# A change to a kernel

A Trainium2 kernel in raw Bass. Each change is traced through the code before it is run; then its result is given, and at the end why.

## The inputs

From the reference program:

~~~python
kernel_name = 'mk_metaformer_d1_conv_nchw2048_r4_ada68d'
_drawn_inputs = setup_inputs
def setup_inputs(seed: int=0):
    np.random.seed(seed)
    _w = jnp.asarray
    def _rec_inputs():
        import jax
        import jax.numpy as jnp
        _gk = jax.random.key(seed)
        x = -7.109e-05 + 0.9999 * jax.random.normal(jax.random.fold_in(_gk, 1), (8, 512, 16, 16), jnp.float32)
        return x
    x = _rec_inputs()
    def _L0_conv_setup():
        import jax, jax.numpy as jnp
        import numpy as np
        BN_EPS = 1e-05
        key = jax.random.key(seed)
        k1, k2 = jax.random.split(key)
        B, C, H, W = (8, 512, 16, 16)
        x = jax.random.normal(k1, (B, C, H, W), dtype=jnp.float32)
        cfc_w = jax.random.normal(k2, (C, 3), dtype=jnp.float32) * 0.1
        bn_w = jnp.ones((C,), dtype=jnp.float32)
        bn_b = jnp.zeros((C,), dtype=jnp.float32)
        return {'x': x, 'cfc_w': cfc_w, 'bn_w': bn_w, 'bn_b': bn_b}
    _L0_conv_all = _L0_conv_setup()
    _L0_conv_in = {k: v for k, v in _L0_conv_all.items() if k in ('cfc_w', 'bn_w', 'bn_b')}
    del _L0_conv_all
    def _L0_ffn_setup():
        import jax, jax.numpy as jnp
        import numpy as np
        def _glu(x, wg, wu, wd):
            return jax.nn.silu(x @ wg) * (x @ wu) @ wd
        key = jax.random.key(seed)
        ks = jax.random.split(key, 8)
        B, S, H, I, E = (4, 512, 512, 512, 8)
        s = 0.02
        return {'hidden_states': jax.random.normal(ks[0], (B, S, H), jnp.float32), 'router_w': jax.random.normal(ks[1], (E, H), jnp.float32) * s, 'w1': jax.random.normal(ks[2], (E, H, I), jnp.float32) * s, 'v1': jax.random.normal(ks[3], (E, H, I), jnp.float32) * s, 'w2': jax.random.normal(ks[4], (E, I, H), jnp.float32) * s, 'shared_gate': jax.random.normal(ks[5], (I, H), jnp.float32) * s, 'shared_up': jax.random.normal(ks[6], (I, H), jnp.float32) * s, 'shared_down': jax.random.normal(ks[7], (H, I), jnp.float32) * s}
    _L0_ffn_all = _L0_ffn_setup()
    _L0_ffn_in = {k: v for k, v in _L0_ffn_all.items() if k in ('router_w', 'w1', 'v1', 'w2', 'shared_gate', 'shared_up', 'shared_down')}
    del _L0_ffn_all
    return {'x': x, 'L0_conv_cfc_w': _L0_conv_in['cfc_w'], 'L0_conv_bn_w': _L0_conv_in['bn_w'], 'L0_conv_bn_b': _L0_conv_in['bn_b'], 'L0_ffn_router_w': _L0_ffn_in['router_w'], 'L0_ffn_w1': _L0_ffn_in['w1'], 'L0_ffn_v1': _L0_ffn_in['v1'], 'L0_ffn_w2': _L0_ffn_in['w2'], 'L0_ffn_shared_gate': _L0_ffn_in['shared_gate'], 'L0_ffn_shared_up': _L0_ffn_in['shared_up'], 'L0_ffn_shared_down': _L0_ffn_in['shared_down']}
def setup_inputs(seed=0):
    import zlib
    import numpy as np
    out = dict(_drawn_inputs(seed))
    spreads = {'L0_conv_bn_w': (1.0, 0.6), 'L0_conv_bn_b': (0.0, 0.522)}
    factors = {'L0_ffn_router_w': 2.829, 'L0_ffn_w1': 2.685}
    for name, (base, spread) in spreads.items():
        noise = np.random.default_rng([zlib.crc32(name.encode()), seed]).standard_normal(out[name].shape)
        drawn = base * np.exp(spread * noise) if base else spread * noise
        out[name] = jnp.asarray(drawn.astype(out[name].dtype))
    for name, factor in factors.items():
        out[name] = (out[name] * factor).astype(out[name].dtype)
    return out
~~~

## The kernel

This version passes the check below. Parts that the changes do not touch are left out, as marked.

~~~python
from contextlib import ExitStack
import concourse.bass as bass
from concourse import mybir
F32 = mybir.dt.float32
F32R = mybir.dt.float32r
BF16 = mybir.dt.bfloat16
I32 = mybir.dt.int32
U32 = mybir.dt.uint32
ALU = mybir.AluOpType
ACT = mybir.ActivationFunctionType
AX_X = mybir.AxisListType.X
ds = bass.ds
P = 128
# ... lines 14 to 16 left out
BIG = 2.0 ** 100
MEAN, STD, MAX = range(3)
GATE, UP, DOWN = range(3)
HI, LO = range(2)
RING = 4
SEARCH_FROM, SEARCH_TO = -24.0, 24.0
# ... lines 23 to 28 stand in the diff
FLAG_COL, COLS = 12, 16
def program(nc, B, x_tok, conv_par, router, weights, xn_d, z_d, out):
    T, C = x_tok.shape
    TPB = T // B
    NT = T // P
    KC = C // P
    E = router.shape[1] // KC
# ... lines 36 to 44 stand in the diff
        def ps(name, shape, dt=F32):
            return ctx.enter_context(nc.psum_tensor(name, shape, dt))
        def sem(name):
            return ctx.enter_context(nc.semaphore(name))
        x_sb = sb("x_sb", [P, NT, C])
        w_parts = sb("w_parts", [P, 2, 3, 2, KC, C], F32R)
        w_raw = sb("w_raw", [P, 3, KC, C])
        xT = sb("xT", [P, RING, 2, KC, P], F32R)
        tiles = sb("tiles", [P, RING, C])
        hidden = sb("hidden", [P, 2, C])
        hT = sb("hT", [P, 2, 2, KC, P], F32R)
        diag = sb("diag", [P, 2, C], F32R)
        scratch = sb("scratch", [P, 2176])
        xg = tiles
        zg = x_sb[:, 0:RING, :]
        ident = sb("ident", [P, P])
        ones = sb("ones", [P, P])
# ... lines 62 to 69 stand in the diff
        pidx = sb("pidx", [P, 2])
        tile_start = sb("tile_start", [P, NT])
# ... lines 72 to 79 stand in the diff
        bn_parts = sb("bn_parts", [P, 4, 6])
        tok_mv = sb("tok_mv", [P, NT, 2])
        tok_rstd = sb("tok_rstd", [P, NT])
        tok_shift = sb("tok_shift", [P, NT])
# ... lines 84 to 98 stand in the diff
        slotinfo = sb("slotinfo", [P, 3, NB])
        tokidx = sb("tokidx", [P, NB], U32)
        scatidx = sb("scatidx", [P, NB], U32)
        rtmp = tiles[:, :, :].rearrange("p a c -> p (a c)")
        tab = scratch[0:1, 1024:1024 + (NB + 1) * COLS].bitcast(I32).rearrange("p (b c) -> p b c", c=COLS)
        GU = ps("GU", [P, 4, C])
        th = ps("th", [P, C])
        tx = ps("tx", [P, C])
        yb = ps("yb", [P, C])
        mb = ps("mb", [P, C])
        x_in = [sem(f"x_in{b}") for b in range(B)]
        conv_in = sem("conv_in")
        router_in = sem("router_in")
        w_in = [sem(f"w_in{k}") for k in range(3)]
        whi = sem("whi")
        wlo = sem("wlo")
        dve_own = sem("dve_own")
        pool_own = sem("pool_own")
        iotas = sem("iotas")
        consts = sem("consts")
# ... lines 119 to 121 left out
        aT_ready = sem("aT_ready")
        bank_measured = sem("bank_measured")
# ... lines 124 to 139 stand in the diff
        diag_ready = sem("diag_ready")
        gates_spread = sem("gates_spread")
# ... lines 142 to 150 left out
        xn_out = [sem(f"xn_out{u}") for u in range(RING)]
        tx_done = sem("tx_done")
# ... lines 153 to 175 left out
        slots_ready = sem("slots_ready")
        tables = sem("tables")
        RANKS, COUNTS = slice(0, NT * E), slice(NT * E, NT * E + E)
        SLOTS = slice(COUNTS.stop, COUNTS.stop + FIELDS * NB)
        block = ctx.enter_context(nc.Block())
        def gu(parity, which):
            return GU[:, 2 * parity + which, :]
        def wset(q, k, part, kc):
            if isinstance(q, int):
                return w_parts[:, q, k, part, kc, :]
            return w_parts[:, ds(q, 1), k, part, kc, :].rearrange("p a c -> p (a c)")
        def tile_of(buf, t):
            if isinstance(t, int):
                return buf[:, t, :]
            return buf[:, ds(t, 1), :].rearrange("p a c -> p (a c)")
        def chosen_flat():
            at = 2 * NT * E + 2 * NT
            return rtmp[:, at:at + NT * E // 2].bitcast(BF16)
# ... lines 194 to 220 left out
        def _(sp):
            def load_w(q, k):
                src = weights[q, k] if isinstance(q, int) else weights[ds(q, 1), k, :, :].rearrange("a p n -> (a p) n")
                sp.dma_start(w_raw[:, k, :, :].rearrange("p k c -> p (k c)"), src).then_inc(w_in[k], 16)
            xv = x_tok.rearrange("(b t p) c -> b p t c", p=P, t=2)
            for b in range(B):
                sp.dma_start(x_sb[:, 2 * b:2 * b + 2, :], xv[b]).then_inc(x_in[b], 16)
            sp.dma_start(conv[:, :], conv_par).then_inc(conv_in, 16)
            sp.dma_start(router_w[:, :, :], router.rearrange("p (k e) -> p k e", k=KC)).then_inc(router_in, 16)
            for k in range(3):
                load_w(0, k)
            for k in range(3):
                sp.wait_ge(wlo, k + 1)
                load_w(1, k)
            def store_xn(t, u):
                sp.wait_ge(xn_ready, t + 1)
                sp.dma_start(xn_d[ds(t * P, P), :], tiles[:, u, :]).then_inc(xn_out[u], 16)
            def store_z(t):
                sp.wait_ge(y_used, t + 1)
# ... lines 240 to 246 stand in the diff
            for k in range(3):
                if k == DOWN:
                    for t in range(NT - RING, NT - 1):
                        store_z(t)
                sp.wait_ge(wlo, 3 + k + 1)
                load_w(2, k)
            store_z(NT - 1)
            with sp.Fori(3, NSETS) as q:
                for k in range(3):
                    sp.wait_ge(wlo, q * 3 + (k - 2))
                    load_w(q, k)
        @block.gpsimd
        def _(pool):
            n_own = [0]
            def own(ins):
                n_own[0] += 1
                ins.then_inc(pool_own, 1)
                pool.wait_ge(pool_own, n_own[0])
            pool.iota(iota_i[:, :], pattern=[[1, P]], base=0, channel_multiplier=0).then_inc(iotas, 1)
            pool.iota(pidx_i[:, :], pattern=[[0, 2]], base=0, channel_multiplier=1).then_inc(iotas, 1)
            pool.memset(powers[:, 0, :], -0.5).then_inc(consts, 1)
            pool.memset(powers[:, 1, :], 0.5).then_inc(consts, 1)
            pool.memset(powers[:, 2, :], -1.0).then_inc(consts, 1)
# ... lines 270 to 293 stand in the diff
                r, m = tok_rstd[:, 2 * b:2 * b + 2], tok_shift[:, 2 * b:2 * b + 2]
                pool.tensor_scalar(m, tok_mv[:, 2 * b:2 * b + 2, 0], -1.0, None, ALU.mult).then_inc(pool_own, 1)
                n_own[0] += 1
                own(pool.tensor_scalar(r, tok_mv[:, 2 * b:2 * b + 2, 1], LN_C_EPS, None, ALU.add))
                own(pool.tensor_tensor(r, r, powers[:, 0, 0:2], ALU.pow))
                pool.tensor_tensor(m, m, r, ALU.mult).then_inc(rstd_a, 1)
            def channel_std(b):
                pool.wait_ge(squares, 2 * (b + 1))
                own(pool.tensor_scalar(z[:, b, 2:4], z[:, b, 2:4], 1.0 / (TPB - 1), None, ALU.mult))
                pool.wait_ge(bank_measured, 2 * b + 1)
                own(pool.tensor_scalar(z[:, b, 0:2], stats[:, b, 0:2, STD], float(TPB) / (TPB - 1), None, ALU.mult))
                pool.tensor_tensor(stats[:, b, :, STD], z[:, b, :], powers[:, 1, 0:KC], ALU.pow).then_inc(std_done, 1)
            for b in range(B):
                token_rstd(b)
                if b >= 2:
                    channel_std(b - 2)
# ... lines 310 to 320 stand in the diff
                if not (isinstance(b, int) and b == 0):
                    pool.wait_ge(gates_spread, b * 2 + (part - 1))
                src = parts[:, b, :] if isinstance(b, int) else parts[:, ds(b, 1), :].rearrange("p a k -> p (a k)")
                pool.tensor_tensor(diag[:, part, :].rearrange("p (k c) -> p k c", k=KC),
                                   ident[:, :].unsqueeze(1).to_broadcast([P, KC, P]),
                                   src.unsqueeze(2).to_broadcast([P, KC, P]), ALU.mult).then_inc(diag_ready, 1)
            def rstd_tile(t, u):
                pool.wait_ge(stats_b, t + 1)
                r = x1_rstd[:, u:u + 1]
                pool.tensor_tensor(r, x1_mv[:, u, 1:2], eps[:, 0:1], ALU.add).then_inc(x1_eps, 1)
# ... lines 331 to 335 left out
            spread_diag(1, HI)
            spread_diag(1, LO)
            rstd_tile(0, 0)
            rstd_tile(1, 1)
            spread_diag(2, HI)
# ... lines 341 to 347 stand in the diff
                        for part in (HI, LO):
                            spread_diag(j * 2 + (3 + u // 2), part)
            split_lo(1, GATE)
# ... lines 351 to 368 left out
            for u in range(RING):
                pool.wait_ge(xn_out[u], 16 * (NT // RING))
            pool.wait_ge(tx_done, NT)
# ... lines 372 to 380 left out
            def fetch_x(b):
                pool.wait_ge(tx_done, NT + b - RING + 1)
# ... lines 383 to 406 left out
        def _(act):
            def split_hi(raw, hi):
                act.activation(hi, raw, ACT.Copy).then_inc(whi, 1)
            act.wait_ge(consts, N_CONSTS)
            act.activation(warm[:, 0:1], eps[:, 0:1], ACT.Sigmoid).then_inc(warmed, 1)
            def token_norm(b):
# ... lines 413 to 415 left out
                for t in (2 * b, 2 * b + 1):
                    act.activation(tiles[:, t % RING, :], x_sb[:, t, :], ACT.Identity, bias=tok_shift[:, t:t + 1],
                                   scale=tok_rstd[:, t:t + 1]).then_inc(a_ready, 1)
            def channel_squares(b):
                aT = GU[:, 2 * (b % 2) + 1, :].rearrange("p (k t) -> p k t", t=TPB)
                junk = scratch[:, P:P + 8 * TPB].rearrange("p (a i k t) -> p a i k t", a=2, i=2, k=2)
# ... lines 422 to 424 left out
                for k in range(2):
                    act.activation(junk[:, b % 2, 0, k, :], aT[:, k, :], ACT.Copy, scale=-1.0 / TPB,
                                   accum_out=neg_mean[:, b, k:k + 1]).then_inc(means, 1)
                act.wait_ge(means, 2 * (b + 1))
                for k in range(2):
                    act.activation(junk[:, b % 2, 1, k, :], aT[:, k, :], ACT.Square, bias=neg_mean[:, b, k:k + 1],
                                   accum_out=z[:, b, 2 + k:3 + k]).then_inc(squares, 1)
            token_norm(0)
            token_norm(1)
            for b in range(B):
# ... lines 435 to 465 stand in the diff
                act.wait_ge(tx_done, n + 1)
                act.activation(xT[:, slot, HI, :, :], tx[:, :].rearrange("p (k t) -> p k t", k=KC), ACT.Copy).then_inc(xhi, 1)
            def silu_gate(n, parity):
                act.wait_ge(g_done, n + 1)
                act.activation(hidden[:, parity, :], gu(parity, GATE), ACT.Silu).then_inc(silu, 1)
            def h_hi(n, parity):
                act.wait_ge(th_done, n + 1)
                act.activation(hT[:, parity, HI, :, :], th[:, :].rearrange("p (k t) -> p k t", k=KC), ACT.Copy).then_inc(hhi, 1)
            norm_a(0, 0)
            norm_a(1, 1)
            norm_a(2, 2)
            norm_a(3, 3)
            act.activation(warm[:, 1:2], eps[:, 0:1], ACT.Silu).then_inc(warmed, 1)
            x_hi(0, 0)
            x_hi(1, 1)
# ... lines 481 to 493 stand in the diff
            x_hi(NT, 0)
            h_hi(NT - 1, 1)
            silu_gate(NT, 0)
            x_hi(NT + 1, 1)
            for k in (GATE, UP):
                act.wait_ge(w_in[k], 16 * 3)
                act.wait_ge(u_done, NT)
                split_hi(w_raw[:, k, :, :], w_parts[:, 0, k, HI, :, :])
            def next_set(entries):
                other, first, loaded, _, *due = entries
                for k in range(3):
                    with act.If(due[k] > 0):
                        act.wait_ge(w_in[k], loaded)
                        act.wait_ge(y_done if k == DOWN else u_done, first + NT)
                        split_hi(w_raw[:, k, :, :], w_parts[:, ds(other, 1), k, HI, :, :].rearrange("p a k c -> p (a k) c"))
            def step(b, u, j, base):
# ... lines 510 to 514 left out
            def last(b, u, j, base):
# ... lines 516 to 520 left out
        def _(dve):
            n_own = [0]
            def note(ins):
                n_own[0] += 1
                ins.then_inc(dve_own, 1)
            def settle():
                dve.wait_ge(dve_own, n_own[0])
            def own(ins):
                note(ins)
                settle()
            dve.wait_ge(iotas, 2)
            dve.tensor_scalar(pidx_i[:, 1:2], pidx_i[:, 1:2], TPART - 1, None, ALU.bitwise_and).then_inc(dve_own, 1)
            n_own[0] += 1
            own(dve.tensor_copy(iota_f[:, :], iota_i[:, :]))
            own(dve.tensor_copy(pidx[:, :], pidx_i[:, :]))
# ... lines 536 to 547 stand in the diff
                    dve.wait_ge(x_in[tokens], 16)
                    for h in range(2):
                        note(dve.bn_stats(bn_parts[:, h, :], x_sb[:, 2 * tokens + h, :]))
                if channels is not None:
                    aT = GU[:, 2 * (channels % 2):2 * (channels % 2) + 2, :].rearrange("p a (h t) -> p a h t", t=TPB)
# ... lines 553 to 560 left out
                if channels is not None:
                    for k in range(2):
                        note(dve.bn_aggr(stats[:, channels, k, 0:2], bn_parts[:, 2 + k, :]))
                    dve.tensor_reduce(stats[:, channels, 0:2, MAX], aT[:, 0, :, :], AX_X, ALU.max).then_inc(bank_measured, 1)
                    dve.wait_ge(squares, 2 * (channels + 1))
                    dve.tensor_reduce(stats[:, channels, 2:4, MAX], aT[:, 1, :, :], AX_X, ALU.max).then_inc(bank_measured, 1)
                settle()
            for b in range(B + 2):
                measure(b if b < B else None, b - 2 if b >= 2 else None)
            dve.wait_ge(consts, N_CONSTS)
            note(dve.tensor_copy(ones_r[:, :], ones[:, :]))
# ... lines 572 to 621 stand in the diff
            own(dve.tensor_tensor(stats_tmp[:, :, :], stats_f, cw, ALU.mult))
            own(dve.tensor_reduce(z[:, :, :], stats_tmp[:, :, :].rearrange("p b (k s) -> p b k s", s=3), AX_X, ALU.add))
            bnw = conv[:, 3 * KC:4 * KC].unsqueeze(1).to_broadcast([P, B, KC])
            bnb = conv[:, 4 * KC:5 * KC].unsqueeze(1).to_broadcast([P, B, KC])
            own(dve.scalar_tensor_tensor(out=z[:, :, :], in0=z[:, :, :], scalar=-1.0 / (1.0 + BN_EPS) ** 0.5, in1=bnw, op0=ALU.mult, op1=ALU.mult))
            dve.tensor_tensor(z[:, :, :], z[:, :, :], bnb, ALU.subtract).then_inc(z_ready, 1)
            def gate_tile(t, u, batch):
# ... lines 629 to 631 left out
                dve.tensor_tensor(buf, buf, mb[:, :], ALU.mult).then_inc(gate_used, 1)
                dve.wait_ge(gate_used, t + 1)
                dve.tensor_tensor(xt, xt, buf, ALU.add).then_inc(x1_ready, 1)
# ... lines 635 to 640 left out
            def norm_tile(t, u):
                dve.wait_ge(rstd_b, t + 1)
                dve.tensor_scalar(tiles[:, u, :], tile_of(x_sb, t), x1_mv[:, u, 0:1], x1_rstd[:, u:u + 1], ALU.subtract, ALU.mult).then_inc(xn_ready, 1)
            def x_lo(n, slot):
                dve.wait_ge(xhi, n + 1)
                dve.tensor_tensor(xT[:, slot, LO, :, :], tx[:, :].rearrange("p (k t) -> p k t", k=KC),
                                  xT[:, slot, HI, :, :].bitcast(F32), ALU.subtract).then_inc(xlo, 1)
            def keep_logits(t, u):
                dve.wait_ge(logits, t + 1)
                dve.tensor_copy(logit_parts[:, t, :] if isinstance(t, int) else tile_of(logit_parts, t), th[:, 0:2 * E]).then_inc(logits_used, 1)
            def h_lo(n, parity):
                dve.wait_ge(hhi, n + 1)
                dve.tensor_tensor(hT[:, parity, LO, :, :], th[:, :].rearrange("p (k t) -> p k t", k=KC),
                                  hT[:, parity, HI, :, :].bitcast(F32), ALU.subtract).then_inc(hlo, 1)
            def gated(n, parity):
                dve.wait_ge(silu, n + 1)
                dve.wait_ge(u_done, n + 1)
                dve.tensor_tensor(hidden[:, parity, :], hidden[:, parity, :], gu(parity, UP), ALU.mult).then_inc(hid_ready, 1)
            def add_shared(t):
                dve.wait_ge(y_done, t + 1)
                xt = tile_of(x_sb, t)
                dve.tensor_tensor(xt, xt, yb[:, :], ALU.add).then_inc(y_used, 1)
# ... lines 663 to 674 left out
            keep_logits(1, 1)
            x_lo(3, 3)
# ... lines 677 to 683 stand in the diff
                    gate_tile(t, u, j * 2 + (2 + u // 2))
                    norm_tile(t, u)
# ... lines 686 to 690 left out
            def carve(space, at, *widths):
                cuts = [at + sum(widths[:i]) for i in range(len(widths) + 1)]
                return [space[:, i:j] for i, j in zip(cuts, cuts[1:])]
            def by_tile(v):
                return v.rearrange("p (t e) -> p t e", e=E)
# ... lines 696 to 702 stand in the diff
            field = field.bitcast(BF16).rearrange("p (t f) -> p t f", f=FIELDS)
            blk = blk.bitcast(BF16).rearrange("p (t b) -> p t b", b=NB)
            inblk, sel = slot_matrices()
            sel = sel.rearrange("p t (f b) -> p t f b", f=FIELDS)
            inT = [P, NT, E]
            def choose():
                dve.wait_ge(logits_used, NT)
                for u in range(RING):
                    dve.wait_ge(xn_out[u], 16 * (NT // RING))
                own(dve.tensor_tensor(L, logit_parts[:, :, 0:E], logit_parts[:, :, E:2 * E], ALU.add))
                own(dve.tensor_reduce(mx, L, AX_X, ALU.max))
                dve.tensor_scalar(route_w[:, :], mx, -1.0, None, ALU.mult).then_inc(w_ready, 1)
# ... lines 715 to 718 left out
                dve.tensor_tensor(chosen, best.unsqueeze(2).to_broadcast(inT), rev, ALU.is_equal).then_inc(chosen_ready, 1)
            def place():
# ... lines 721 to 735 left out
                dve.tensor_tensor(inblk, iota_f[:, :].unsqueeze(1).to_broadcast([P, NT, P]),
                                  slot_bj[:, 1, :].unsqueeze(2).to_broadcast([P, NT, P]), ALU.is_equal).then_inc(sel_ready, 1)
# ... lines 738 to 781 left out
            def block_table():
# ... lines 783 to 802 left out
                note(dve.tensor_copy(tab[0:1, 0:NB, 0:TOTAL_COL + 1], ft[:, :, 0:TOTAL_COL + 1]))
                own(dve.tensor_copy(tab[0:1, 0:NB, OTHER_COL:FLAG_COL + 3], ft[:, :, OTHER_COL:FLAG_COL + 3]))
                dve.engine_nop().then_inc(tables, 1)
            def next_set(entries, ks):
# ... lines 807 to 813 stand in the diff
            def add_routed(n, b, u, count):
                dve.wait_ge(y_done, n + 1)
                dve.wait_ge(zg_in[u], count)
                dve.scalar_tensor_tensor(out=zg[:, u, :], in0=yb[:, :], scalar=slotinfo[:, 2, ds(b, 1)], in1=zg[:, u, :],
                                         op0=ALU.mult, op1=ALU.add).then_inc(y_used, 1)
# ... lines 819 to 839 left out
            def step(b, u, j, base):
# ... lines 841 to 847 left out
            def last(b, u, j, base):
# ... lines 849 to 854 left out
        def _(pe):
            pe.wait_ge(consts, N_CONSTS)
            for b in range(B):
                if b >= 2:
                    pe.wait_ge(bank_measured, 2 * (b - 1))
                    pe.wait_ge(squares, 2 * (b - 1))
                aT = GU[:, 2 * (b % 2):2 * (b % 2) + 2, :].rearrange("p a (h t) -> p (a h) t", t=TPB)
                for h in range(2):
                    t = 2 * b + h
                    pe.wait_ge(a_ready, t + 1)
# ... lines 865 to 882 stand in the diff
                for part in (HI, LO):
                    pe.wait_ge(diag_ready, b * 2 + (1 + part))
                    mm = pe.matmul(mb[:, :], ones_r[:, :], diag[:, part, :], start=(part == HI), stop=(part == LO))
                    mm.then_inc(gates_spread, 1)
            def transpose_x(n, src):
                if not (isinstance(n, int) and n == 0):
                    pe.wait_ge(xlo, n)
                for k in range(KC):
                    last = pe.transpose(tx[:, k * P:(k + 1) * P], src[:, k * P:(k + 1) * P], ident[:, :])
                last.then_inc(tx_done, 1)
            def transpose_h(n, parity):
                pe.wait_ge(hid_ready, n + 1)
                for k in range(KC):
                    last = pe.transpose(th[:, k * P:(k + 1) * P], hidden[:, parity, k * P:(k + 1) * P], ident[:, :])
                last.then_inc(th_done, 1)
            def product(dst, left, q, k):
                i = 0
                for kc in range(KC):
                    for lp, wp in ((HI, HI), (HI, LO), (LO, HI)):
                        last = pe.matmul(dst, left[:, lp, kc, :], wset(q, k, wp, kc), start=(i == 0), stop=(i == 3 * KC - 1))
                        i += 1
                return last
            def gate_product(n, slot, parity, q, before):
                pe.wait_ge(wlo, before + 1)
                pe.wait_ge(xlo, n + 1)
                product(gu(parity, GATE), xT[:, slot], q, GATE).then_inc(g_done, 1)
            def up_product(n, slot, parity, q, before):
                pe.wait_ge(wlo, before + 2)
                product(gu(parity, UP), xT[:, slot], q, UP).then_inc(u_done, 1)
            def down_product(n, parity, q, before):
                pe.wait_ge(wlo, before + 3)
                pe.wait_ge(hlo, n + 1)
                product(yb[:, :], hT[:, parity], q, DOWN).then_inc(y_done, 1)
            def route(t, slot):
# ... lines 917 to 919 left out
                for kc in range(KC):
                    for lp in (HI, LO):
                        last = pe.matmul(th[:, 0:2 * E], xT[:, slot, lp, kc, :], router_parts[:, kc, :, :].rearrange("p h e -> p (h e)"),
                                         start=(kc == 0 and lp == HI), stop=(kc == KC - 1 and lp == LO))
                last.then_inc(logits, 1)
# ... lines 925 to 936 left out
            prepare(3)
            up_product(0, 0, 0, 0, 0)
# ... lines 939 to 945 stand in the diff
                    pe.wait_ge(logits_used, n + RING)
                    transpose_h(n, u % 2)
# ... lines 948 to 954 left out
            def rank():
# ... lines 956 to 962 left out
                for i in range(NT):
                    last = pe.matmul(mb[:, COUNTS], ones_bf[:, :], oh[:, i * E:(i + 1) * E], start=(i == 0), stop=(i == NT - 1))
                last.then_inc(rank_done, 1)
            def fill_slots():
                inblk, sel = slot_matrices()
                pe.wait_ge(sel_ready, 1 + FIELDS)
                for i in range(NT):
                    last = pe.matmul(mb[:, SLOTS], inblk[:, i, :], sel[:, i, :], start=(i == 0), stop=(i == NT - 1))
                last.then_inc(slots_done, 1)
# ... lines 972 to 995 left out
            def step(b, u, j, base):
                n = b + NT
                ahead = (u + 2) % RING
# ... lines 999 to 1005 left out
            def last(b, u, j, base):
# ... lines 1007 to 1011 left out
def kernel(x, L0_conv_cfc_w, L0_conv_bn_w, L0_conv_bn_b, L0_ffn_router_w, L0_ffn_w1, L0_ffn_v1, L0_ffn_w2,
# ... lines 1013 to 1017 left out
    batch, chans, height, width = x.shape
    kc = chans // P
# ... lines 1020 to 1031 left out
    ins = [nc.dram_tensor(n, a.shape, F32, kind="ExternalInput").ap() for n, a in arrays.items()]
# ... lines 1033 to 1037 left out
    got = r.results[0]["out"]
    return np.ascontiguousarray(got.reshape(batch, height, width, chans).transpose(0, 3, 1, 2))
~~~

## The check

Each version is built for the chip and then run in the instruction-level simulator with its race detector on. The run must end, and the outputs must be finite and agree with the reference within bounds. A version can fail by a data race, a semaphore race, a deadlock, NaN or inf, wrong values, a read of memory that it has not written, or a refusal by the build. The simulator fills memory that was never written with NaN and refuses most reads of bytes that still belong to an earlier tile.

## Change 1, to the kernel above

~~~diff
--- before.py
+++ after.py
@@ -23,6 +23,8 @@
 SEARCH_STEPS = 7
 N_CONSTS = 13
 FIELDS = 6
+TPART = 16
+BY_ACT = 768
 SLOT_COL, READY_COL, SLOT2_COL, READY2_COL = range(4)
 TOTAL_COL = 4
 OTHER_COL, FIRST_COL, LOADED_COL, BEFORE_COL = range(8, 12)
@@ -36,9 +38,8 @@
     NSETS = weights.shape[0]
     NB = -(-(NT + E - 1) // RING) * RING
     NV = 3 * C
-    TPART = P // B
     SURE = (NT - 1) // RING * RING
-    assert C == 512 and KC == 4 and TPB == 2 * P and NSETS == E + 1 and E == 8
+    assert TPART * B == P and C == 512 and KC == 4 and TPB == 2 * P and NSETS == E + 1 and E == 8
     with ExitStack() as ctx:
         def sb(name, shape, dt=F32):
             return ctx.enter_context(nc.sbuf_tensor(name, shape, dt))
@@ -62,8 +63,8 @@
         ones_r = sb("ones_r", [P, P], F32R)
         ones_bf = sb("ones_bf", [P, P], BF16)
         upper = sb("upper", [P, P], BF16)
-        same_batch = sb("same_batch", [P, B, TPART])
-        batch_pick = sb("batch_pick", [P, B])
+        same_batch = sb("same_batch", [P, B, TPART], BF16)
+        others = hidden[:, 0, 0:P].rearrange("p (b r) -> p b r", b=B)
         iota_f = sb("iota_f", [P, P])
         iota_i = scratch[:, 0:P].bitcast(I32)
         pidx_i = sb("pidx_i", [P, 2], I32)
@@ -72,8 +73,7 @@
         rev8 = sb("rev8", [P, E])
         powers = sb("powers", [P, 4, B * KC])
         eps = sb("eps", [P, 1])
-        room = sb("room", [P, 1])
-        steps = sb("steps", [P, 2, SEARCH_STEPS])
+        steps = sb("steps", [P, SEARCH_STEPS])
         conv = sb("conv", [P, KC * 5])
         router_w = sb("router_w", [P, KC, E])
         router_parts = sb("router_parts", [P, KC, 2, E], F32R)
@@ -84,15 +84,17 @@
         x1_mv = sb("x1_mv", [P, RING, 2])
         x1_rstd = sb("x1_rstd", [P, RING])
         neg_mean = sb("neg_mean", [P, B, KC // 2])
-        stats = sb("stats", [P, B, KC, 3])
-        count_junk = xT[:, :, :, :, :].rearrange("p r i k t -> p (r i k t)")[:, 0:NV]
+        stats_rows = sb("stats_rows", [P, B, TPART])
+        stats_f = stats_rows[:, :, 0:KC * 3]
+        stats = stats_f.rearrange("p b (k s) -> p b k s", s=3)
         stats_tmp = tiles[:, 3, 0:B * KC * 3].rearrange("p (b s) -> p b s", b=B)
         z = sb("z", [P, B, KC])
         gates_hi = sb("gates_hi", [P, B + 1, KC], F32R)
         gates = sb("gates", [P, B + 1, KC])
         search = sb("search", [P, 16])
-        sign_sum = sb("sign_sum", [P, 2])
-        med_diag = sb("med_diag", [P, B])
+        sign_sum = sb("sign_sum", [P, 1])
+        counts_bf = sb("counts_bf", [P, 2], BF16)
+        slice_junk = hidden[:, 1, 0:2 * P].rearrange("p (a c) -> p a c", a=2)
         warm = sb("warm", [P, 2])
         logit_parts = sb("logit_parts", [P, NT, 2 * E])
         route_w = sb("route_w", [P, NT])
@@ -124,16 +126,18 @@
         means = sem("means")
         squares = sem("squares")
         std_done = sem("std_done")
-        spread_ready = sem("spread_ready")
+        means_kept = sem("means_kept")
         v_ready = sem("v_ready")
         thr_ready = sem("thr_ready")
-        pen_ready = sem("pen_ready")
-        v1_counted = sem("v1_counted")
         sign_summed = sem("sign_summed")
-        signs = sem("signs")
         below = sem("below")
         n_below = sem("n_below")
-        med_diag_ready = sem("med_diag_ready")
+        least_ready = sem("least_ready")
+        least_spread = sem("least_spread")
+        v1_counted = sem("v1_counted")
+        n_upto_v1 = sem("n_upto_v1")
+        median_ready = sem("median_ready")
+        whi_first = sem("whi_first")
         medians_ready = sem("medians_ready")
         z_ready = sem("z_ready")
         g_ready = sem("g_ready")
@@ -240,7 +244,7 @@
                 sp.dma_start(z_d[ds(t * P, P), :], tile_of(x_sb, t)).then_inc(z_out, 16)
             for t in range(RING):
                 store_xn(t, t)
-            with sp.Fori(0, NT // RING - 1) as j:
+            for j in range(NT // RING - 1):
                 for u in range(RING):
                     store_xn(j * RING + (RING + u), u)
                     store_z(j * RING + u)
@@ -270,24 +274,25 @@
             pool.memset(powers[:, 3, :], 2.718281828459045).then_inc(consts, 1)
             pool.memset(eps[:, :], LN_T_EPS).then_inc(consts, 1)
             pool.memset(ones[:, :], 1.0).then_inc(consts, 1)
-            pool.memset(room[:, :], NV // 2 - 0.5 - C / 2).then_inc(consts, 1)
+            pool.memset(stats_rows[:, :, KC * 3:TPART], BIG).then_inc(consts, 1)
             pool.memset(ones_bf[:, :], 1.0).then_inc(consts, 1)
             pool.memset(gates[:, B, :], 0.0).then_inc(consts, 1)
             pool.memset(ident[:, :], 0.0).then_inc(pool_own, 1)
-            pool.memset(batch_pick[:, :], 0.0).then_inc(pool_own, 1)
+            pool.memset(others[:, :, :], 0.0).then_inc(pool_own, 1)
             pool.memset(same_batch[:, :, :], 1.0).then_inc(pool_own, 1)
             n_own[0] = 3
             own(pool.memset(upper[:, :], 1.0))
             pool.affine_select(out=ident[:, :], in_=ident[:, :], compare_op=ALU.not_equal, fill=1.0, base=0,
                                pattern=[[-1, P]], channel_multiplier=1).then_inc(consts, 1)
-            pool.affine_select(out=batch_pick[:, :], in_=batch_pick[:, :], compare_op=ALU.not_equal, fill=1.0, base=0,
-                               pattern=[[-TPART, B]], channel_multiplier=1).then_inc(consts, 1)
             pool.affine_select(out=upper[:, :], in_=upper[:, :], compare_op=ALU.is_gt, fill=0.0, base=0,
                                pattern=[[1, P]], channel_multiplier=-1).then_inc(consts, 1)
-            own(pool.affine_select(out=same_batch[:, :, :], in_=same_batch[:, :, :], compare_op=ALU.is_ge, fill=0.0, base=0,
-                                   pattern=[[-TPART, B], [0, TPART]], channel_multiplier=1))
-            pool.affine_select(out=same_batch[:, :, :], in_=same_batch[:, :, :], compare_op=ALU.is_ge, fill=0.0,
-                               base=TPART - 1, pattern=[[TPART, B], [0, TPART]], channel_multiplier=-1).then_inc(consts, 1)
+            def in_batch(compare, fill, base, step, tile):
+                return pool.affine_select(out=tile[:, :, :], in_=tile[:, :, :], compare_op=compare, fill=fill, base=base,
+                                          pattern=[[step, B], [0, TPART]], channel_multiplier=-1 if step > 0 else 1)
+            own(in_batch(ALU.is_ge, 0.0, 0, -TPART, same_batch))
+            in_batch(ALU.is_ge, 0.0, TPART - 1, TPART, same_batch).then_inc(consts, 1)
+            own(in_batch(ALU.is_ge, BIG, 0, -TPART, others))
+            in_batch(ALU.is_ge, BIG, TPART - 1, TPART, others).then_inc(consts, 1)
             pool.wait_ge(consts, N_CONSTS)
             def token_rstd(b):
                 pool.wait_ge(stats_a, b + 1)
@@ -310,11 +315,15 @@
             channel_std(B - 2)
             channel_std(B - 1)
             def split_lo(q, k):
-                pool.wait_ge(whi, 3 * q + k + 1)
+                pool.wait_ge(whi, 3 * (q - 1) + k + 1)
                 pool.tensor_tensor(w_parts[:, q % 2, k, LO, :, :], w_raw[:, k, :, :], w_parts[:, q % 2, k, HI, :, :].bitcast(F32),
                                    ALU.subtract).then_inc(wlo, 1)
             for k in range(3):
-                split_lo(0, k)
+                for kc in range(KC):
+                    pool.wait_ge(whi_first, k * KC + kc + 1)
+                    low = pool.tensor_tensor(w_parts[:, 0, k, LO, kc, :], w_raw[:, k, kc, :],
+                                             w_parts[:, 0, k, HI, kc, :].bitcast(F32), ALU.subtract)
+                low.then_inc(wlo, 1)
             pool.wait_ge(g_ready, 2)
             def spread_diag(b, part):
                 parts = gates_hi[:, :, :].bitcast(F32) if part == HI else gates
@@ -341,7 +350,7 @@
             spread_diag(2, LO)
             rstd_tile(2, 2)
             rstd_tile(3, 3)
-            with pool.Fori(0, NT // RING - 1) as j:
+            for j in range(NT // RING - 1):
                 for u in range(RING):
                     rstd_tile(j * RING + (RING + u), u)
                     if u % 2 == 1:
@@ -435,31 +444,29 @@
                 channel_squares(b)
                 if b + 2 < B:
                     token_norm(b + 2)
-            def first_hi(q, k):
-                act.wait_ge(w_in[k], 16 * (q + 1))
-                split_hi(w_raw[:, k, :, :], w_parts[:, q, k, HI, :, :])
+            def first_hi(c):
+                k, kc = divmod(c, KC)
+                if kc == 0:
+                    act.wait_ge(w_in[k], 16)
+                act.activation(w_parts[:, 0, k, HI, kc, :], w_raw[:, k, kc, :], ACT.Copy).then_inc(whi_first, 1)
+            sign_junk = scratch[:, P:P + BY_ACT]
+            V_act = GU[:, 0:3, :].rearrange("p a c -> p (a c)")[:, NV - BY_ACT:NV]
             for i in range(SEARCH_STEPS):
                 act.wait_ge(thr_ready, i + 1)
-                act.activation(tiles[:, 3, :], GU[:, 2, :], ACT.Sign, bias=search[:, 3:4], scale=-1.0,
+                act.activation(sign_junk, V_act, ACT.Sign, bias=search[:, 3:4], scale=-1.0,
                                accum_out=sign_sum[:, 0:1]).then_inc(sign_summed, 1)
-                act.wait_ge(sign_summed, i + 1)
-                act.activation(sign_sum[:, 1:2], sign_sum[:, 0:1], ACT.Identity, bias=room[:, 0:1], scale=-0.5).then_inc(signs, 1)
-                if i < 3:
-                    first_hi(0, i)
-            for k in range(2):
-                first_hi(1, k)
-            act.wait_ge(pen_ready, 2)
-            act.activation(count_junk, scratch[:, 0:NV], ACT.Copy, scale=1.0 / BIG, accum_out=search[:, 5:6]).then_inc(v1_counted, 1)
-            first_hi(1, DOWN)
+                first_hi(i)
+            for c in range(SEARCH_STEPS, 3 * KC):
+                first_hi(c)
             act.wait_ge(z_ready, 1)
             act.activation(gates[:, 0:B, :], z[:, :, :], ACT.Sigmoid, scale=-1.0).then_inc(g_ready, 1)
             act.wait_ge(g_ready, 1)
             act.activation(gates_hi[:, :, :], gates[:, :, :], ACT.Copy).then_inc(g_ready, 1)
             def norm_a(t, u):
                 act.wait_ge(z_ready, 1)
-                if not isinstance(t, int):
-                    act.wait_ge(xn_out[u], (t - u) * 4)
-                    act.wait_ge(tx_done, t - 3)
+                if t >= RING:
+                    act.wait_ge(xn_out[u], 16 * (t // RING))
+                    act.wait_ge(tx_done, t - RING + 1)
                 bias, scale = (v[:, t:t + 1] if isinstance(t, int) else v[:, ds(t, 1)] for v in (tok_shift, tok_rstd))
                 act.activation(tiles[:, u, :], tile_of(x_sb, t), ACT.Identity, bias=bias, scale=scale).then_inc(a_again, 1)
             def x_hi(n, slot):
@@ -481,13 +488,16 @@
             x_hi(2, 2)
             silu_gate(0, 0)
             x_hi(3, 3)
-            with act.Fori(0, NT // RING - 1) as j:
-                for u in range(RING):
-                    n = j * RING + u
-                    norm_a(n + RING, u)
-                    h_hi(n, u % 2)
-                    silu_gate(n + 1, (u + 1) % 2)
-                    x_hi(n + RING, u)
+            for n in range(NT - RING):
+                u = n % RING
+                norm_a(n + RING, u)
+                h_hi(n, u % 2)
+                silu_gate(n + 1, (u + 1) % 2)
+                x_hi(n + RING, u)
+                if n in (2, 4, 6):
+                    k = n // 2 - 1
+                    act.wait_ge(w_in[k], 16 * 2)
+                    split_hi(w_raw[:, k, :, :], w_parts[:, 1, k, HI, :, :])
             for n in range(NT - RING, NT - 1):
                 h_hi(n, n % 2)
                 silu_gate(n + 1, (n + 1) % 2)
@@ -536,12 +546,9 @@
             dve.tensor_scalar(tile_start[:, :], iota_f[:, 0:NT], float(P), None, ALU.mult).then_inc(dve_own, 1)
             dve.tensor_scalar(rev8[:, :], iota_f[:, 0:E], -1.0, float(E), ALU.mult, ALU.add).then_inc(dve_own, 1)
             n_own[0] += 2
-            width = SEARCH_TO - SEARCH_FROM
-            for i in range(SEARCH_STEPS):
-                step = width / (TPART + 1) ** (i + 1)
-                dve.memset(steps[:, 0, i:i + 1], step).then_inc(dve_own, 1)
-                dve.tensor_scalar(steps[:, 1, i:i + 1], pidx[:, 1:2], 1.0, step, ALU.add, ALU.mult).then_inc(dve_own, 1)
-                n_own[0] += 2
+            step_of = [(SEARCH_TO - SEARCH_FROM) / (TPART + 1) ** (i + 1) for i in range(SEARCH_STEPS)]
+            for i, step in enumerate(step_of):
+                note(dve.tensor_scalar(steps[:, i:i + 1], pidx[:, 1:2], 1.0, step, ALU.add, ALU.mult))
             own(dve.memset(search[:, 0:1], SEARCH_FROM))
             def measure(tokens, channels):
                 if tokens is not None:
@@ -572,50 +579,52 @@
             dve.wait_ge(router_in, 16)
             own(dve.tensor_copy(router_parts[:, :, HI, :], router_w[:, :, :]))
             dve.tensor_tensor(router_parts[:, :, LO, :], router_w[:, :, :], router_parts[:, :, HI, :].bitcast(F32), ALU.subtract).then_inc(router_ready, 1)
-            spread_in = scratch[:, 0:NV].rearrange("p (s b r) -> p s b r", s=KC * 3, b=B)
             dve.wait_ge(means, 2 * B)
-            own(dve.tensor_scalar(stats[:, :, 2:4, MEAN], neg_mean[:, :, :], -1.0, None, ALU.mult))
-            dve.wait_ge(bank_measured, 2 * B)
+            dve.tensor_scalar(stats[:, :, 2:4, MEAN], neg_mean[:, :, :], -1.0, None, ALU.mult).then_inc(means_kept, 1)
             dve.wait_ge(std_done, B)
-            stats_f = stats[:, :, :, :].rearrange("p b k s -> p b (k s)")
-            dve.tensor_copy(spread_in, stats_f.rearrange("p b s -> p s b").unsqueeze(3).to_broadcast([P, KC * 3, B, TPART])).then_inc(spread_ready, 1)
-            V = GU[:, 0:3, :].rearrange("p a c -> p (a c)")
+            low, cnt, thr, v1, m2, cand, ahead = (search[:, i:i + 1] for i in (0, 1, 3, 4, 6, 7, 8))
+            by_dve = NV - BY_ACT
+            V_dve = GU[:, 0:3, :].rearrange("p a c -> p (a c)")[:, 0:by_dve]
+            junk = tiles[:, 0:3, :].rearrange("p a c -> p (a c)")[:, 0:by_dve]
+            dve.tensor_scalar(thr, low, steps[:, 0:1], None, ALU.add).then_inc(thr_ready, 1)
             dve.wait_ge(v_ready, 1)
-            low, cnt, ind, thr, v1, c1, m2, cand, ahead = (search[:, i:i + 1] for i in range(9))
-            junk = tiles[:, 0:3, :].rearrange("p a c -> p (a c)")
-            V2 = GU[:, 0:2, :].rearrange("p a c -> p (a c)")
-            junk2 = tiles[:, 0:2, :].rearrange("p a c -> p (a c)")
-            dve.tensor_tensor(thr, low, steps[:, 1, 0:1], ALU.add).then_inc(thr_ready, 1)
             dve.wait_ge(thr_ready, 1)
             for i in range(SEARCH_STEPS):
-                own(dve.tensor_scalar(junk2, V2, thr, 0.0, ALU.is_le, ALU.add, accum_out=cnt))
+                own(dve.tensor_scalar(junk, V_dve, thr, float((BY_ACT + 1 - NV) / 2), ALU.is_le, ALU.add, accum_out=cnt))
+                dve.wait_ge(sign_summed, i + 1)
+                dve.tensor_scalar(counts_bf[:, 0:1], cnt, -2.0, sign_sum[:, 0:1], ALU.mult, ALU.is_gt).then_inc(below, 1)
+                if i:
+                    own(dve.scalar_tensor_tensor(out=low, in0=yb[:, i - 1:i], scalar=step_of[i - 1], in1=low, op0=ALU.mult, op1=ALU.add))
                 if i + 1 < SEARCH_STEPS:
-                    note(dve.tensor_tensor(ahead, low, steps[:, 1, i + 1:i + 2], ALU.add))
-                dve.wait_ge(signs, i + 1)
-                dve.tensor_tensor(ind, cnt, sign_sum[:, 1:2], ALU.is_lt).then_inc(below, 1)
-                settle()
-                dve.wait_ge(n_below, i + 1)
-                if i + 1 < SEARCH_STEPS:
-                    dve.scalar_tensor_tensor(out=thr, in0=yb[:, 0:1], scalar=steps[:, 0, i:i + 1], in1=ahead, op0=ALU.mult,
+                    own(dve.tensor_scalar(ahead, low, steps[:, i + 1:i + 2], None, ALU.add))
+                    dve.wait_ge(n_below, i + 1)
+                    dve.scalar_tensor_tensor(out=thr, in0=yb[:, i:i + 1], scalar=step_of[i], in1=ahead, op0=ALU.mult,
                                              op1=ALU.add).then_inc(thr_ready, 1)
                     dve.wait_ge(thr_ready, i + 2)
-                own(dve.scalar_tensor_tensor(out=low, in0=yb[:, 0:1], scalar=steps[:, 0, i:i + 1], in1=low, op0=ALU.mult, op1=ALU.add))
-            pen = scratch[:, 0:NV]
-            def least(outside, bound, least):
-                dve.tensor_scalar(pen, V, bound, BIG, outside, ALU.mult).then_inc(pen_ready, 1)
-                dve.wait_ge(pen_ready, 1 if bound is low else 2)
-                own(dve.tensor_tensor_reduce(junk, V, pen, 1.0, 3e38, ALU.add, ALU.min, least))
-            least(ALU.is_lt, low, v1)
-            least(ALU.is_le, v1, m2)
+            dve.wait_ge(n_below, SEARCH_STEPS)
+            own(dve.scalar_tensor_tensor(out=low, in0=yb[:, SEARCH_STEPS - 1:SEARCH_STEPS], scalar=step_of[-1], in1=low,
+                                         op0=ALU.mult, op1=ALU.add))
+            slices = GU[:, 3, 0:P]
+            pen, folded = slice_junk[:, 0, :], slice_junk[:, 1, :]
+            others_f = hidden[:, 0, 0:P]
+            def least_of_batch(n, least, mine):
+                dve.tensor_tensor_reduce(folded, slices, pen, 1.0, 3e38, ALU.add, ALU.min, mine).then_inc(least_ready, 1)
+                dve.wait_ge(least_spread, n)
+                own(dve.tensor_tensor_reduce(folded, tx[:, (n - 1) * P:n * P], others_f, 1.0, 3e38, ALU.add, ALU.min, least))
+            own(dve.tensor_scalar(pen, slices, low, BIG, ALU.is_lt, ALU.mult))
+            least_of_batch(1, v1, search[:, 9:10])
+            dve.tensor_scalar(pen, slices, v1, 0.0, ALU.is_le, ALU.add, accum_out=counts_bf[:, 1:2]).then_inc(v1_counted, 1)
             dve.wait_ge(v1_counted, 1)
-            own(dve.tensor_scalar(cand, c1, NV // 2 + 0.5, BIG, ALU.is_lt, ALU.mult))
-            own(dve.tensor_tensor(cand, cand, v1, ALU.add))
-            own(dve.tensor_tensor(m2, m2, cand, ALU.min))
-            own(dve.tensor_tensor(m2, m2, v1, ALU.add))
-            dve.tensor_scalar(med_diag[:, :], batch_pick[:, :], m2, 0.5, ALU.mult, ALU.mult).then_inc(med_diag_ready, 1)
+            own(dve.tensor_scalar(pen, pen, BIG, None, ALU.mult))
+            least_of_batch(2, m2, search[:, 10:11])
+            dve.wait_ge(n_upto_v1, 1)
+            own(dve.tensor_scalar(cand, yb[:, 8:9], NV // 2 + 0.5, BIG, ALU.is_lt, ALU.mult))
+            own(dve.tensor_scalar(cand, cand, v1, m2, ALU.add, ALU.min))
+            dve.tensor_scalar(cand, cand, v1, 0.5, ALU.add, ALU.mult).then_inc(median_ready, 1)
             dve.wait_ge(medians_ready, 1)
             cw = conv[:, 0:KC * 3].unsqueeze(1).to_broadcast([P, B, KC * 3])
-            own(dve.tensor_tensor(stats_tmp[:, :, :], stats_f, yb[:, 8:8 + B].unsqueeze(2).to_broadcast([P, B, KC * 3]), ALU.subtract))
+            medians = tx[:, 2 * P:3 * P].rearrange("p (b r) -> p b r", b=B)[:, :, 0:1]
+            own(dve.tensor_tensor(stats_tmp[:, :, :], stats_f, medians.to_broadcast([P, B, KC * 3]), ALU.subtract))
             own(dve.tensor_tensor(stats_f, stats_tmp[:, :, :], stats_tmp[:, :, :], ALU.mult))
             own(dve.tensor_tensor(stats_f, stats_f, stats_tmp[:, :, :], ALU.mult))
             dve.wait_ge(conv_in, 16)
@@ -677,7 +686,7 @@
             gated(0, 0)
             keep_logits(2, 2)
             keep_logits(3, 3)
-            with dve.Fori(0, NT // RING - 1) as j:
+            for j in range(NT // RING - 1):
                 for u in range(RING):
                     n = j * RING + u
                     t = n + RING
@@ -696,7 +705,7 @@
             TE = NT * E
             L, score, mx, best, chosen, rank, first_slot, cmp, slot, slot_i, slot_bj, field, wrest, blk = carve(
                 rtmp, 0, TE, TE, NT, NT, TE // 2, TE, E, TE, NT, 2 * NT, 2 * NT, NT * FIELDS // 2, NT, NT * NB // 2)
-            nblk, end, first = carve(stats[:, :, :, :].rearrange("p b k s -> p (b k s)"), 0, E, E, E)
+            nblk, end, first = carve(stats_rows[:, :, :].rearrange("p b r -> p (b r)"), 0, E, E, E)
             L, score, rank, chosen = (by_tile(v) for v in (L, score, rank, chosen.bitcast(BF16)))
             cmp = cmp.rearrange("p (e t) -> p e t", e=E)
             slot_i, slot_bj = (v.rearrange("p (a t) -> p a t", a=2) for v in (slot_i.bitcast(I32), slot_bj))
@@ -807,7 +816,7 @@
                 other, _, _, before, *due = entries
                 for k in ks:
                     with dve.If(due[k] > 0):
-                        dve.wait_ge(whi, before + (k + 4))
+                        dve.wait_ge(whi, before + (k + 1))
                         dve.wait_ge(wlo, before + (k + 3))
                         lo, hi = (w_parts[:, ds(other, 1), k, part, :, :].rearrange("p a k c -> p (a k) c") for part in (LO, HI))
                         dve.tensor_tensor(lo, w_raw[:, k, :, :], hi.bitcast(F32), ALU.subtract).then_inc(wlo, 1)
@@ -865,18 +874,27 @@
                     for k in range(KC):
                         last = pe.transpose(aT[:, k, h * P:(h + 1) * P], tiles[:, t % RING, k * P:(k + 1) * P], ident[:, :])
                 last.then_inc(aT_ready, 1)
-            spread_in = scratch[:, 0:NV].rearrange("p (s r) -> p s r", s=KC * 3)
-            pe.wait_ge(spread_ready, 1)
+            pe.wait_ge(means_kept, 1)
+            pe.wait_ge(std_done, B)
             pe.wait_ge(bank_measured, 2 * B)
             V = GU[:, 0:3, :].rearrange("p a c -> p (a c)")
             for s in range(KC * 3):
-                last = pe.transpose(V[:, s * P:(s + 1) * P], spread_in[:, s, :], ident[:, :])
-            last.then_inc(v_ready, 1)
+                pe.transpose(V[:, s * P:(s + 1) * P], stats_rows[:, :, s:s + 1].to_broadcast([P, B, TPART]), ident[:, :])
+            pe.transpose(GU[:, 3, 0:P], stats_rows[:, :, :].rearrange("p b r -> p (b r)"), ident[:, :]).then_inc(v_ready, 1)
+            mates = same_batch[:, :, :].rearrange("p b r -> p (b r)")
             for i in range(SEARCH_STEPS):
                 pe.wait_ge(below, i + 1)
-                pe.matmul(yb[:, 0:1], same_batch[:, :, :].rearrange("p b r -> p (b r)"), search[:, 2:3], start=True, stop=True).then_inc(n_below, 1)
-            pe.wait_ge(med_diag_ready, 1)
-            pe.matmul(yb[:, 8:8 + B], ones[:, :], med_diag[:, :], start=True, stop=True).then_inc(medians_ready, 1)
+                pe.matmul(yb[:, i:i + 1], mates, counts_bf[:, 0:1], start=True, stop=True).then_inc(n_below, 1)
+            def to_all(to, column):
+                return pe.transpose(tx[:, to * P:(to + 1) * P], search[:, column:column + 1].to_broadcast([P, P]), ident[:, :])
+            pe.wait_ge(least_ready, 1)
+            to_all(0, 9).then_inc(least_spread, 1)
+            pe.wait_ge(v1_counted, 1)
+            pe.matmul(yb[:, 8:9], mates, counts_bf[:, 1:2], start=True, stop=True).then_inc(n_upto_v1, 1)
+            pe.wait_ge(least_ready, 2)
+            to_all(1, 10).then_inc(least_spread, 1)
+            pe.wait_ge(median_ready, 1)
+            to_all(2, 7).then_inc(medians_ready, 1)
             def spread_gate(b):
                 if not (isinstance(b, int) and b == 0):
                     pe.wait_ge(gate_used, 2 * b if isinstance(b, int) else b * 2)
@@ -939,7 +957,7 @@
             route(2, 2)
             spread_gate(2)
             route(3, 3)
-            with pe.Fori(0, NT // RING - 1) as j:
+            for j in range(NT // RING - 1):
                 for u in range(RING):
                     n = j * RING + u
                     gate_product(n + 1, (u + 1) % RING, (u + 1) % 2, 0, 0)
~~~

### Trace

1. The diff, hunk by hunk.
   - Constants: `TPART = 16` and `BY_ACT = 768` become global.
   - Buffers: `same_batch` becomes bf16. `others` and `slice_junk` alias `hidden`. `stats` becomes a view of `stats_rows` [P, 8, 16]. `steps` shrinks, `counts_bf` arrives, and `room`, `med_diag`, `batch_pick` and `count_junk` go.
   - Semaphores: in come `means_kept`, `least_ready`, `least_spread`, `n_upto_v1`, `median_ready`, `whi_first`. Out go `spread_ready`, `pen_ready`, `signs`, `med_diag_ready`.
   - SP: the Fori is unrolled.
   - Pool: new constants, first weight set split in 12 pieces, `split_lo` threshold lowered by 3, Fori unrolled.
   - ACT: sign counts over `V_act` (768 columns of `GU`) into `scratch`, `first_hi(c)` by piece, set 1 split inside the tile loop.
   - DVE: the median search is rewritten, `next_set` waits for `whi` at `before + (k + 1)`.
   - PE: transposes read `stats_rows` directly, one more goes to `GU[:, 3, 0:P]`, results go to `yb` columns and `tx`.

2. Does `N_CONSTS = 13` still match? Powers give 4, then `eps`, `ones`, the `stats_rows` pad, `ones_bf` and `gates` make 9. `ident`, `upper`, `same_batch` and `others` make 13. Three `pool_own` increments precede `n_own[0] = 3`, and the `upper` memset makes 4. The counts agree.

3. Are all of `stats_rows` written before PE transposes them? Columns 12 to 15 come from the Pool memset under `consts`, which PE awaits first. STD comes under `std_done >= 8`, MAX under `bank_measured >= 16`. The bank-0 means come from `bn_aggr`, settled by `settle()` before the DVE issues the instruction carrying `means_kept`, and that instruction writes the other means. PE awaits all three. `GU` banks 0 to 3 are free of ACT, since Pool awaited `squares` before `std_done`.

4. Who tells ACT that `V` exists? PE writes it: `pe.transpose(V[:, s * P:(s + 1) * P], ...)` for s = 0 to 11, then the transpose into `GU[:, 3, 0:P]` carries `.then_inc(v_ready, 1)`. `V_act` is columns 768 to 1535, written by s = 6 to 11, in banks 1 and 2.
   The ACT loop prints in full: `act.wait_ge(thr_ready, i + 1)`, then `act.activation(sign_junk, V_act, ACT.Sign, ...)`. ACT has no `v_ready` wait there.

5. Does `thr_ready` carry `v_ready`? Before the change the DVE did `dve.wait_ge(v_ready, 1)` and then incremented `thr_ready`, so ACT inherited it. Now the order is `dve.tensor_scalar(thr, low, steps[:, 0:1], None, ALU.add).then_inc(thr_ready, 1)` followed by `dve.wait_ge(v_ready, 1)`. The first `thr_ready` therefore depends only on `means >= 16`, `std_done >= 8` and earlier DVE work. None of that includes the transposes, which wait for the same `std_done`.

6. Trip i = 0 by hand. `std_done` reaches 8. PE starts 13 fp32 transposes. The DVE runs one [P, 1] instruction and raises `thr_ready` to 1. ACT passes its wait and streams 768 columns of banks 1 and 2 while PE is still writing them.
   Could an earlier ACT wait cover it? Before the loop the printed ACT code has token norms and `channel_squares`; those belong to measurement, which precedes the transposes. The unprinted lines inside them run before `squares` reaches 16, which PE's transposes themselves need through `std_done`, so a `v_ready` wait there would deadlock. No order exists between ACT's read and PE's write. This is a data race, and a TensorE write against a ScalarE read of one bank × quadrant, which the Trainium skill's PSUM page lists as a `PSUM_COLLISION`.

7. Trips i >= 1: `thr_ready` 2 follows the DVE's `v_ready` wait, so those reads are ordered against the transposes. Only the first trip is exposed on this point.

8. Does the split share a bank? `V_dve` is columns 0 to 767 and `V_act` 768 to 1535; bank 1 holds 512 to 1023, so the DVE and ACT both read bank 1 with nothing between them on each trip. The old split was by whole banks. The PSUM page counts reads against reads as a collision too.

9. `yb`: after `below` reaches i + 1, PE writes `yb[:, i:i + 1]` while the DVE reads `yb[:, i - 1:i]` for `low`. The bytes are disjoint, the bank is the same, and no wait separates them for i = 1 to 6. It is another bank overlap, though not a byte race.

10. Search arithmetic: the condition `-2 * cnt > sign_sum` with an offset of (769 - 1536) / 2 = -383.5 gives 2·le + 2·less - 768 < 767 barring ties, that is a total below 767.5, as before, provided the offset enters the accumulator once. The Trainium skill does not say how it enters; the case stays open.

11. Weights: `whi_first` reaches 12, and Pool waits k*4 + kc + 1 and raises `wlo` after the fourth piece. Then `whi` starts at set 1: Pool waits 3*(1-1) + k + 1, ACT supplies 1, 2, 3 at n = 2, 4, 6, and `load_w(1, k)` was queued on `wlo` k + 1. `next_set`'s drop from `k + 4` to `k + 1` matches the three missing increments.

12. `tx` and `hidden`: `to_all(1, 10)` waits `least_ready` 2, after the DVE's owned read of the first columns. `others` is last read before `median_ready`, and `silu_gate(0, 0)` comes through `z_ready` and `g_done`. Both are ordered. `norm_a`'s thresholds 16 * (t // 4) and t - 3 equal the old expressions.

13. Weighing: ACT's first sign count reads PSUM that PE writes with no ordering at all, and it holds on every schedule because no wait chain joins the two. It precedes the bank overlaps of steps 8 and 9 and any effect on values. Forecast: the race detector reports a data race on `GU` between PE's transposes and ACT's first `Sign`.

Verdict before the run: it fails with a data race (chance of passing: 4 in 100).

### Result

The version was refused by the build.

~~~text
AssertionError: matmul: the stationary operand (lhsT) lowers to [[128, 128], [16, 8], [0, 16]], which must be a [K, M] pattern with exactly one free dimension (got 3 dims including the partition dim); slice or rearrange lhsT so its free dims merge (the compiler back end: "RHS AP can only have one free dimension")
  line 1054, in kernel: program(nc, batch, *ins, xn_d, z_d, out)
  line 863, in program: @block.tensor
  line 882, in _: pe.transpose(V[:, s * P:(s + 1) * P], stats_rows[:, :, s:s + 1].to_broadcast([P, B, TPART]), ident[:, :])
~~~

## Trying a fix

The build refuses the first of PE's twelve transposes into `V`. Its input becomes the stationary operand of a matmul. `stats_rows[:, :, s:s + 1].to_broadcast([P, B, TPART])` lowers to 128 partitions of step 128, then 8 batches of step 16 and 16 repeats of step 0. Steps 16 and 0 cannot merge, and the operand may have only one free dimension. The change set this off by dropping the DVE copy into `spread_in`. Rows of 128 contiguous values must exist before PE reads, so the copy into `scratch[:, 0:NV]` returns; the whole-row transpose and `to_all` already have one free dimension. Separately, steps 4 to 6 are right: ACT's first `Sign` lacks `v_ready`. That wait also keeps `sign_junk` off the copied rows until PE has read them.

~~~diff
--- before.py
+++ after.py
@@ -452,4 +452,5 @@
             sign_junk = scratch[:, P:P + BY_ACT]
             V_act = GU[:, 0:3, :].rearrange("p a c -> p (a c)")[:, NV - BY_ACT:NV]
+            act.wait_ge(v_ready, 1)
             for i in range(SEARCH_STEPS):
                 act.wait_ge(thr_ready, i + 1)
@@ -582,5 +583,9 @@
             dve.wait_ge(means, 2 * B)
             dve.tensor_scalar(stats[:, :, 2:4, MEAN], neg_mean[:, :, :], -1.0, None, ALU.mult).then_inc(means_kept, 1)
+            dve.wait_ge(means_kept, 1)
+            dve.wait_ge(bank_measured, 2 * B)
             dve.wait_ge(std_done, B)
+            spread_in = scratch[:, 0:NV].rearrange("p (s b r) -> p s b r", s=KC * 3, b=B)
+            dve.tensor_copy(spread_in, stats_f.rearrange("p b s -> p s b").unsqueeze(3).to_broadcast([P, KC * 3, B, TPART])).then_inc(means_kept, 1)
             low, cnt, thr, v1, m2, cand, ahead = (search[:, i:i + 1] for i in (0, 1, 3, 4, 6, 7, 8))
             by_dve = NV - BY_ACT
@@ -875,10 +880,10 @@
                         last = pe.transpose(aT[:, k, h * P:(h + 1) * P], tiles[:, t % RING, k * P:(k + 1) * P], ident[:, :])
                 last.then_inc(aT_ready, 1)
-            pe.wait_ge(means_kept, 1)
+            pe.wait_ge(means_kept, 2)
             pe.wait_ge(std_done, B)
             pe.wait_ge(bank_measured, 2 * B)
             V = GU[:, 0:3, :].rearrange("p a c -> p (a c)")
             for s in range(KC * 3):
-                pe.transpose(V[:, s * P:(s + 1) * P], stats_rows[:, :, s:s + 1].to_broadcast([P, B, TPART]), ident[:, :])
+                pe.transpose(V[:, s * P:(s + 1) * P], scratch[:, s * P:(s + 1) * P], ident[:, :])
             pe.transpose(GU[:, 3, 0:P], stats_rows[:, :, :].rearrange("p b r -> p (b r)"), ident[:, :]).then_inc(v_ready, 1)
             mates = same_batch[:, :, :].rearrange("p b r -> p (b r)")
~~~

Each stationary operand is now one run of 128 columns. `means_kept` 2 follows the means and the copy, and `v_ready` orders ACT's `Sign` and its writes to `scratch` after all transposes. `scratch` is free by then, since `std_done` follows every `squares`. No wait is circular. Risks that the build error hid are the bank overlaps of steps 8 and 9, how -383.5 enters the accumulator, and the left-out lines. The balance favours a pass. Chance of passing: 70 in 100.

The patched version failed with a data race.

~~~text
PsumBankConflict: PSUM bank conflict (core 0): DVE READ(GU) and the earlier Activation READ(GU) both use PSUM bank 1, partitions 0-31, and nothing orders them: the earlier instruction is Activation instruction #50 and engine DVE is only synchronized with Activation instructions through #49. Two engines may not access one 2048-byte PSUM bank within the same 32-partition quadrant at the same time, reads included and whether or not their bytes overlap (here partitions 0-127 on Activation and 0-127 on DVE): the bank is one single-ported RAM per partition and the hardware does not arbitrate. On trn2 the NEFF runs to completion and NRT reports TRAINIUM_NC_ERROR_TYPE_PSUM_COLLISION (NRT_EXEC_COMPLETED_WITH_ERR, code 1004), a colliding read can return corrupted data and a colliding Activation or DVE write is mostly dropped; measured for every pairing of a PE write, an Activation read or write and a DVE read or write in one block, clean across quadrants and across banks. Order the two with a semaphore wait, or put them on different banks. (neuron-cc's scheduler fences such pairs, in a pass co
~~~

### A second try, on top of the first

The first fault is gone: the kernel builds and runs past the transposes. The run shows another that it hid, the one of step 8. `BY_ACT = 768` gives ACT columns 768 to 1535 and the DVE 0 to 767, while a bank holds 512 fp32 columns, so both engines read bank 1 of `GU`. After `thr_ready` the two counts run side by side, and the DVE waits for `sign_summed` only after its own. The message, cut at its end, names exactly these two reads. A wait would serialise the split, so its border must be a bank's: `BY_ACT = 512` leaves ACT bank 2. The offset then becomes -511.5 and still tests a total below 767.5. Step 9 is the same slip in `yb`: the `low` update reads it after `below` has released PE's next matmul, so it moves before `below`.

~~~diff
--- before.py
+++ after.py
@@ -25,5 +25,5 @@
 FIELDS = 6
 TPART = 16
-BY_ACT = 768
+BY_ACT = 512
 SLOT_COL, READY_COL, SLOT2_COL, READY2_COL = range(4)
 TOTAL_COL = 4
@@ -597,8 +597,8 @@
             for i in range(SEARCH_STEPS):
                 own(dve.tensor_scalar(junk, V_dve, thr, float((BY_ACT + 1 - NV) / 2), ALU.is_le, ALU.add, accum_out=cnt))
+                if i:
+                    own(dve.scalar_tensor_tensor(out=low, in0=yb[:, i - 1:i], scalar=step_of[i - 1], in1=low, op0=ALU.mult, op1=ALU.add))
                 dve.wait_ge(sign_summed, i + 1)
                 dve.tensor_scalar(counts_bf[:, 0:1], cnt, -2.0, sign_sum[:, 0:1], ALU.mult, ALU.is_gt).then_inc(below, 1)
-                if i:
-                    own(dve.scalar_tensor_tensor(out=low, in0=yb[:, i - 1:i], scalar=step_of[i - 1], in1=low, op0=ALU.mult, op1=ALU.add))
                 if i + 1 < SEARCH_STEPS:
                     own(dve.tensor_scalar(ahead, low, steps[:, i + 1:i + 2], None, ALU.add))
~~~

The DVE now counts banks 0 and 1 and ACT bank 2. Every DVE read of `yb` in the search is complete before `below` lets PE write that bank again, and `n_below` was awaited in the trip before. No count of increments changes. The later `tx` and `yb` handovers all go through settled reads. Still open are the accumulator's treatment of -511.5 and left-out lines, so a pass is more likely than not. Chance of passing: 74 in 100.

The patched version passed the check.

The passing run confirms that the kernel builds and that the check reports no fault; the patched version was not run on a chip. The `v_ready` wait and the earlier `low` update were never tested alone. The patch cures the refusal and the conflict. It gives up PE's direct read of `stats_rows` for the twelve transposes into `V`, and a third of ACT's columns. "Each stationary operand is now one run" is false: `to_all` still repeats one column with step 0. It builds, so "Rows of 128 contiguous values must exist" is stricter than the rule, which asks for one free dimension.

## Why change 1 failed

The rule comes from the assertion: outside DoubleRow, a stationary operand must lower to exactly one free dimension. These two dims would merge only if the outer step equalled inner step × inner count, and 16 is not 0 × 16. Before the change, `spread_in[:, s, :]` supplied contiguous values.

The second rule comes from the first try's run: two engines may not read one PSUM bank and quadrant unordered. The old split, banks 0 and 1 against `GU[:, 2, :]`, kept to it.

The trace in hindsight. Step 3 took up the transposed operand and asked only whether its bytes were written; step 4 quoted the instruction's destination and dropped its source. The trace assumed that the sliced broadcast was a legal PE operand, although the shape [P, 8, 16], the slice and the broadcast are printed.

The race of steps 4 to 6 follows from the printed waits, but no run shows it, since the first try added the wait together with the cure of the refusal. Step 8 holds: the first try's run stopped on that overlap. Step 9's overlap was removed in the patched version before a run could report it. Step 10 left the offset open; the patched version passed with it recomputed for 512 columns. Step 13's forecast is false: it named a fault of the run, while the build refuses the version before any run. Step 6 likewise took it that PE starts the 13 transposes.

To carry over. When a change lets a matmul or transpose read a sliced broadcast directly in place of a materialised copy, write out the stationary operand's steps and counts and check that its free dims merge into one. When it moves the border of work split between two engines in PSUM, check that the border is still a bank's, or else that the two engines are ordered by a wait or work in different quadrants.
